# A change to a kernel

A Trainium2 kernel in Tile for eight cores. Each change is traced through the code before it is run; then its result is given, and at the end why.

## The inputs

From the reference program:

~~~python
kernel_name = 'mk_adaln_ffn_d1_seqx_r8_1d7a0b'
~~~

The reference program's inputs, by name, type and shape, before any split over the cores:

~~~text
x: bfloat16 [8, 128, 256]
cond_2048: bfloat16 [8, 256]
L0_cond_Wq: bfloat16 [128, 128]
L0_cond_Wo: bfloat16 [128, 128]
L0_ffn_gate_w: bfloat16 [32, 256]
L0_ffn_w1: bfloat16 [32, 256, 176]
L0_ffn_w2: bfloat16 [32, 176, 256]
L0_ffn_w3: bfloat16 [32, 256, 176]
L0_ffn_sw1: bfloat16 [256, 352]
L0_ffn_sw2: bfloat16 [352, 256]
L0_ffn_sw3: bfloat16 [256, 352]
~~~

## The kernel

This version passes the check below.

~~~python
from contextlib import ExitStack
import ml_dtypes
import numpy as np
from concourse import bass, mybir
from concourse.libnrt import (
    PhysicalAddress,
    get_dma_mask_from_physical,
    logical_to_physical_core_id,
)
BF = mybir.dt.bfloat16
F32 = mybir.dt.float32
ACT = mybir.ActivationFunctionType
ALU = mybir.AluOpType
AX = mybir.AxisListType
POOL = mybir.EngineType.Pool
NEG = -1e30
SAFE = 240.0
def input_shard_spec():
    m = ("core_a", "core_b", "hbm")
    return {
        "x": (m, None, None),
        "cond_2048": (m, None),
        "L0_ffn_w1": ("hbm", None, None),
        "L0_ffn_w3": ("hbm", None, None),
        "L0_ffn_w2": (("core_b", "hbm"), None, None),
    }
def _phys(lg, node):
    return logical_to_physical_core_id(lg, node & 1, trn_type="TRN2")
def _sync(tc, a, b):
    tc.add_manual_dep(
        a.ins,
        b.ins.name,
        mybir.DependencyInfo(mybir.DependencyClass.Sync, mybir.DependencyReason.DATA),
        reason="order of loads",
    )
def kernel(tc, ins, outs):
    nc = tc.nc
    out = outs[0]
    x, cond = ins["x"], ins["cond_2048"]
    Wq, Wo = ins["L0_cond_Wq"], ins["L0_cond_Wo"]
    gw = ins["L0_ffn_gate_w"]
    w1, w2, w3 = ins["L0_ffn_w1"], ins["L0_ffn_w2"], ins["L0_ffn_w3"]
    sw1, sw2, sw3 = ins["L0_ffn_sw1"], ins["L0_ffn_sw2"], ins["L0_ffn_sw3"]
    lt = np.repeat(np.tril(np.ones((8, 8)), -1), 128, axis=1).astype(ml_dtypes.bfloat16)
    lt_d = nc.inline_tensor(lt, name="lt_d")
    with ExitStack() as st:
        cp = st.enter_context(tc.sbuf_pool(name="cp", bufs=1))
        wp = st.enter_context(tc.sbuf_pool(name="wp", bufs=1))
        wk = st.enter_context(tc.sbuf_pool(name="wk", bufs=3))
        pp = st.enter_context(tc.psum_pool(name="pp", bufs=1))
        def ring(shape, dt, name):
            return pp.tile(shape, dt, tag="r", name=name, bufs=6)
        x_sb = cp.tile([128, 256], BF, name="x_sb")
        wq_sb = cp.tile([128, 128], BF, name="wq_sb")
        wo_sb = cp.tile([128, 128], BF, name="wo_sb")
        mcol = cp.tile([128, 2], BF, name="mcol")
        mrow = cp.tile([1, 256], BF, name="mrow")
        gw_sb = cp.tile([32, 256], BF, name="gw_sb")
        lt_sb = cp.tile([1, 8, 128], BF, name="lt_sb")
        warm = cp.tile([1, 2], F32, name="warm")
        nc.sync.dma_start(out=wq_sb[:], in_=Wq[:, :])
        nc.sync.dma_start(out=x_sb[:], in_=x[0])
        nc.sync.dma_start(out=wo_sb[:], in_=Wo[:, :])
        ident = cp.tile([128, 128], BF, name="ident")
        tri = cp.tile([128, 128], BF, name="tri")
        ones = cp.tile([128, 128], BF, name="ones")
        wqT = cp.tile([128, 8, 32], BF, name="wqT")
        th = cp.tile([128, 32], F32, name="th")
        wqc = cp.tile([128, 128], BF, name="wqc")
        v_sb = cp.tile([128, 2, 8, 17], BF, name="v_sb")
        s1 = wp.tile([128, 2, 352], BF, name="s1")
        s3 = wp.tile([128, 2, 352], BF, name="s3")
        s2 = wp.tile([128, 3, 256], BF, name="s2")
        W1 = [wp.tile([128, 2, 8, 176], BF, name=f"w1_{b}") for b in range(4)]
        W3 = [wp.tile([128, 2, 8, 176], BF, name=f"w3_{b}") for b in range(4)]
        W2 = [wp.tile([128, 11, 256], BF, name=f"w2_{b}") for b in range(4)]
        S2 = wp.tile([128, 11, 256], BF, name="S2")
        ST = [wp.tile([128, 2, 2, 2, 2, 176], BF, name=f"st{b}") for b in range(4)]
        every = cp.tile([1, 8, 32], BF, name="every")
        yall = [cp.tile([128, 4, 256], BF, name=f"yall{g}") for g in range(2)]
        for g in range(2):
            nc.vector.memset(yall[g][:], 0.0)
        nc.gpsimd.memset(ones[:], 1.0)
        nc.gpsimd.dma_start(out=mcol[:], in_=cond[0].rearrange("(p j) -> p j", j=2))
        nc.gpsimd.affine_select(
            out=ident[:], in_=ones[:], pattern=[[-1, 128]], compare_op=ALU.is_equal,
            fill=0.0, base=0, channel_multiplier=1,
        )
        nc.gpsimd.dma_start(out=mrow[:], in_=cond[:, :])
        nc.gpsimd.dma_start(out=gw_sb[:], in_=gw[:, :])
        cc = st.enter_context(
            tc.collective(
                replica_groups=[list(range(8))],
                shared_outs=[every[:], yall[0][:], yall[1][:]] + [t[:] for t in W1 + W3 + W2],
                sems=16,
            )
        )
        landed = {}
        def load(key, out_, in_):
            d = nc.sync.dma_start(out=out_, in_=in_)
            done = list(landed.values())
            if len(done) >= 4:
                _sync(tc, d, done[-4])
            landed[key] = d
        def stage(b):
            for k, w in enumerate((w1, w3)):
                for q in range(2):
                    e0 = 8 * q + 2 * b
                    load(
                        (b, k, q),
                        ST[b][:, k, q],
                        w[e0 : e0 + 2].rearrange("e (p j) i -> p e (j i)", j=2),
                    )
        w2v = w2.rearrange("e i d -> (e i) d").rearrange("(p m) d -> p m d", m=11)
        stage(0)
        load("s1", s1[:], sw1[:, :].rearrange("(p j) i -> p j i", j=2))
        load("s3", s3[:], sw3[:, :].rearrange("(p j) i -> p j i", j=2))
        load("d0", S2[0:64], w2v[0:64])
        stage(1)
        stage(2)
        load("d1", S2[64:128], w2v[64:128])
        load("s2a", s2[:, 0:2], sw2[0:256].rearrange("(m p) d -> p m d", p=128))
        load("s2b", s2[0:96, 2], sw2[256:352])
        stage(3)
        cs, ls, ys = cc.sems[0], cc.sems[1], cc.sems[2:4]
        ws, vs = (cc.sems[4:8], cc.sems[8:12]), cc.sems[12:16]
        def to(arm, q):
            r = arm.logical % 8
            p = PhysicalAddress.from_phys(_phys(arm.logical - r + q, arm.node_id_4))
            return dict(rid=p.rid, pnc=p.pnc)
        def share(seq):
            for arm in tc.SwitchCoreId([POOL], n=256):
                r = arm.logical % 8
                z, q4 = r & 1, r & 3
                for kind, b in seq:
                    if kind == "d":
                        pieces = [
                            (
                                [bass.Src(S2[32 * b : 32 * b + 32])],
                                [
                                    bass.Dst(
                                        W2[b][32 * q4 : 32 * q4 + 32],
                                        write_sem=vs[b].sem,
                                        **to(arm, c),
                                    )
                                    for c in (r, r ^ 1, r ^ 2, r ^ 3)
                                ],
                            )
                        ]
                    else:
                        pieces = [
                            (
                                [bass.Src(ST[b][:, kind, q, e, j])],
                                [
                                    bass.Dst(
                                        (W1, W3)[kind][b][:, j, 4 * z + 2 * q + e],
                                        write_sem=ws[kind][b].sem,
                                        **to(arm, c),
                                    )
                                    for c in (r, r ^ 1)
                                ],
                            )
                            for q in range(2)
                            for e in range(2)
                            for j in range(2)
                        ]
                    cc.remote_dma_fused(
                        [bass.RemoteDMATransfer(pieces=pieces, dma_engine_mask=0xFFFF)],
                        local_sem=ls,
                    )
            for kind, b in seq:
                if kind == "d":
                    cc.wait_inc(vs[b], 64, acquire=[W2[b][:]])
                else:
                    cc.wait_inc(ws[kind][b], 32, acquire=[(W1, W3)[kind][b][:]])
        share([(0, 0)])
        share([(1, 0)])
        pid = nc.gpsimd.partition_id()
        nc.gpsimd.dma_start(
            out=lt_sb[:], in_=lt_d[bass.ds(pid, 1), :].rearrange("o (r p) -> o r p", p=128)
        )
        nc.gpsimd.affine_select(
            out=tri[:], in_=ones[:], pattern=[[1, 128]], compare_op=ALU.is_gt,
            fill=0.0, base=0, channel_multiplier=-1,
        )
        share([("d", 0), ("d", 1)])
        share([(0, 1)])
        share([(1, 1)])
        st.enter_context(
            tc.manual_schedule(
                engines={mybir.EngineType.PE, mybir.EngineType.Activation, mybir.EngineType.DVE}
            )
        )
        nc.vector.memset(warm[:], 0.0)
        nc.scalar.activation(warm[:], warm[:], ACT.Exp)
        nc.vector.memset(wqT[:], 0.0)
        def idle(n):
            for _ in range(n):
                nc.tensor.matmul(dm[:], lhsT=ident[:], rhs=ident[:], start=True, stop=True)
        qT = [cp.tile([128, 2, 128], BF, name=f"qT{u}") for u in range(2)]
        ctxT = cp.tile([128, 2, 128], BF, name="ctxT")
        cT = cp.tile([128, 2, 128], BF, name="cT")
        PA = cp.tile([128, 4, 2, 2, 128], BF, name="PA")
        PB = cp.tile([128, 4, 2, 128], BF, name="PB")
        PC = cp.tile([128, 4, 2, 128], BF, name="PC")
        woT = cp.tile([128, 128], BF, name="woT")
        gwT = cp.tile([128, 2, 32], BF, name="gwT")
        rec = cp.tile([128, 2, 8], F32, name="rec")
        ctxn = cp.tile([128, 2, 8, 16], BF, name="ctxn")
        nmrow = cp.tile([1, 256], BF, name="nmrow")
        xs = cp.tile([128, 1], F32, name="xs")
        xsb = cp.tile([128, 1], BF, name="xsb")
        sq = cp.tile([128, 16, 16], F32, name="sq")
        mb = cp.tile([128, 2, 128], F32, name="mb")
        sqh = cp.tile([128, 16], F32, name="sqh")
        sqm = cp.tile([128, 1], BF, name="sqm")
        big = cp.tile([1, 1], F32, name="big")
        flag = cp.tile([1, 1], mybir.dt.int32, name="flag")
        vmc = cp.tile([128, 1], BF, name="vmc")
        vw = cp.tile([1, 128], BF, name="vw")
        def small(shape, dt, name, tag="m"):
            return pp.tile(shape, dt, tag=tag, name=name)
        dm = small([128, 128], F32, "dm", "c")
        tp = ring([128, 128], BF, "tp")
        nc.tensor.transpose(tp[:], wq_sb[:], ident[:])
        nc.vector.tensor_copy(wqT[:, :, 0:16], tp[:].rearrange("p (h c) -> p h c", c=16))
        nc.scalar.copy(wqc[:], tp[:])
        for u in range(2):
            t = ring([128, 256], F32, "qp")
            nc.tensor.matmul(
                t[:],
                lhsT=wqT[:, 4 * u : 4 * u + 4, :].rearrange("p h c -> p (h c)"),
                rhs=x_sb[:].rearrange("d (p j) -> d j p", j=2),
                start=True,
                stop=True,
            )
            eng = nc.scalar.copy if u == 0 else nc.vector.tensor_copy
            eng(qT[u][:].rearrange("p j q -> p (j q)"), t[:])
        vp = ring([128, 2, 8, 16], F32, "vp")
        for t in range(2):
            nc.tensor.matmul(vp[:, t], lhsT=x_sb[:, t::2], rhs=wqc[:], start=True, stop=True)
        nc.scalar.activation(sq[:], vp[:].rearrange("p t h c -> p (t h) c"), ACT.Square)
        wop = small([128, 128], BF, "wop")
        nc.tensor.transpose(wop[:], wo_sb[:], ident[:])
        sA = [ring([128, 2, 256], F32, "sA") for _ in range(4)]
        for u in range(2):
            for i in range(4):
                nc.tensor.matmul(
                    sA[i][:, u],
                    lhsT=qT[u][32 * i : 32 * i + 32, 0],
                    rhs=qT[u][32 * i : 32 * i + 32].rearrange("p j q -> p (j q)"),
                    start=True,
                    stop=True,
                )
        for i in range(4):
            nc.scalar.activation(
                PA[:, i].rearrange("p u j q -> p u (j q)"), sA[i][:], ACT.Exp, scale=0.25
            )
        nc.vector.tensor_reduce(sqh[:], sq[:], AX.X, ALU.add)
        nc.vector.tensor_reduce(xs[:], x_sb[:], AX.X, ALU.add)
        nc.vector.tensor_reduce(sqm[:], sqh[:], AX.X, ALU.max)
        nc.vector.tensor_scalar_mul(xsb[:], xs[:], 1.0 / 256.0)
        sqp = ring([1, 128], F32, "sqp")
        nc.tensor.matmul(sqp[:], lhsT=sqm[:], rhs=ident[:], start=True, stop=True)
        vmp = ring([128, 1], F32, "vmp")
        nc.tensor.matmul(vmp[:], lhsT=wqc[:], rhs=xsb[:], start=True, stop=True)
        def values(t):
            nc.vector.tensor_scalar(
                v_sb[:, t, :, 0:16], vp[:, t], mcol[:, t : t + 1], None, ALU.mult
            )
            nc.vector.tensor_scalar(
                v_sb[:, t, :, 16:17],
                mcol[:, t : t + 1].unsqueeze(1).broadcast_to([128, 8, 1]),
                1e-30,
                None,
                ALU.max,
            )
        values(0)
        nc.vector.tensor_reduce(big[:], sqp[:], AX.X, ALU.max)
        values(1)
        nc.vector.tensor_scalar(flag[:], big[:], SAFE, None, ALU.is_gt)
        nc.vector.tensor_copy(woT[:], wop[:])
        nc.vector.tensor_copy(vmc[:], vmp[:])
        nc.vector.tensor_scalar(nmrow[:], mrow[:], -1.0, 1.0, ALU.mult, ALU.add)
        sB = [ring([128, 2, 128], F32, "sB") for _ in range(4)]
        def scores_b(ii):
            for u in range(2):
                for i in ii:
                    nc.tensor.matmul(
                        sB[i][:, u],
                        lhsT=qT[u][32 * i : 32 * i + 32, 1],
                        rhs=qT[u][32 * i : 32 * i + 32, 1],
                        start=True,
                        stop=True,
                    )
        def flip(pc, ii):
            for k, i in enumerate(ii):
                for u in range(2):
                    nc.tensor.transpose(pc[:, k, u], PA[:, i, u, 1], ident[:])
        def unload(pc, ii):
            n = len(ii)
            nc.vector.tensor_copy(PC[:, ii[0] : ii[0] + n], pc[:, 0:n])
        scores_b([0, 1])
        pc0 = small([128, 2, 2, 128], BF, "pc0")
        flip(pc0, [0, 1])
        unload(pc0, [0, 1])
        pc2 = ring([128, 1, 2, 128], BF, "pc2")
        flip(pc2, [2])
        scores_b([2, 3])
        for i in range(4):
            nc.scalar.activation(PB[:, i], sB[i][:], ACT.Exp, scale=0.25)
        pc3 = ring([128, 1, 2, 128], BF, "pc3")
        flip(pc3, [3])
        unsafe = nc.values_load(
            flag[:],
            engines=(
                mybir.EngineType.PE,
                mybir.EngineType.Activation,
                mybir.EngineType.DVE,
            ),
            skip_runtime_bounds_check_because="the flag is only compared with zero",
        )
        unload(pc2, [2])
        unload(pc3, [3])
        with tc.If(unsafe):
            negm = cp.tile([1, 2, 128], BF, name="negm")
            fm = cp.tile([128, 1], F32, name="fm")
            fp = cp.tile([128, 2, 128], BF, name="fp")
            nc.vector.tensor_scalar(
                negm[:], mrow[:].rearrange("o (p j) -> o j p", j=2), -4 * NEG, 4 * NEG,
                ALU.mult, ALU.add,
            )
            for j in range(2):
                for i in range(4):
                    for u in range(2):
                        fs = ring([128, 2, 128], F32, "fs")
                        nc.tensor.matmul(
                            fs[:],
                            lhsT=qT[u][32 * i : 32 * i + 32, j],
                            rhs=qT[u][32 * i : 32 * i + 32],
                            start=True,
                            stop=False,
                        )
                        nc.tensor.matmul(
                            fs[:], lhsT=ones[0:1, :], rhs=negm[:], start=False, stop=True
                        )
                        nc.vector.tensor_reduce(fm[:], fs[:], AX.XY, ALU.max)
                        nc.vector.tensor_scalar_mul(fm[:], fm[:], -0.25)
                        nc.scalar.activation(fp[:], fs[:], ACT.Exp, bias=fm[:], scale=0.25)
                        ft = ring([128, 2, 128], BF, "ft")
                        for kt in range(2):
                            nc.tensor.transpose(ft[:, kt], fp[:, kt], ident[:])
                        last = PC if j == 0 else PB
                        nc.vector.tensor_copy(PA[:, i, u, j], ft[:, 0])
                        nc.vector.tensor_copy(last[:, i, u], ft[:, 1])
        cps = [ring([128, 8, 32], F32, "cps0"), ring([128, 8, 32], F32, "cps1")]
        def context(j):
            for i in range(4):
                for u in range(2):
                    h = 4 * u + i
                    last = PC if j == 0 else PB
                    for kt, l in enumerate((PA[:, i, u, j], last[:, i, u])):
                        nc.tensor.matmul(
                            cps[j][:, h, 0:17],
                            lhsT=l,
                            rhs=v_sb[:, kt, h],
                            start=kt == 0,
                            stop=kt == 1,
                        )
        def normalize(j):
            nc.vector.reciprocal(rec[:, j], cps[j][:, :, 16])
            nc.vector.tensor_tensor(
                ctxn[:, j],
                cps[j][:, :, 0:16],
                rec[:, j].unsqueeze(2).broadcast_to([128, 8, 16]),
                ALU.mult,
            )
        def turn(j, copy):
            ctp = ring([128, 128], BF, "ctp")
            nc.tensor.transpose(ctp[:], ctxn[:, j].rearrange("p h c -> p (h c)"), ident[:])
            copy(ctxT[:, j], ctp[:])
        def project(j):
            cpj = ring([128, 128], F32, "cpj")
            nc.tensor.matmul(cpj[:], lhsT=ctxT[:, j], rhs=woT[:], start=True, stop=True)
            nc.vector.scalar_tensor_tensor(
                cT[:, j], cpj[:], mcol[:, j : j + 1], mb[:, j], ALU.mult, ALU.add
            )
        context(0)
        normalize(0)
        context(1)
        gwp = ring([128, 2, 32], BF, "gwp")
        for j in range(2):
            nc.tensor.transpose(gwp[:, j], gw_sb[:, j::2], ident[0:32, 0:32])
        vwp = ring([1, 128], F32, "vwp")
        nc.tensor.matmul(vwp[:], lhsT=vmc[:], rhs=woT[:], start=True, stop=True)
        turn(0, nc.scalar.copy)
        normalize(1)
        nc.vector.tensor_copy(vw[:], vwp[:])
        idle(3)
        turn(1, nc.scalar.copy)
        mbp = ring([128, 2, 128], F32, "mbp")
        for j in range(2):
            nc.tensor.matmul(mbp[:, j], lhsT=nmrow[:, j::2], rhs=vw[:], start=True, stop=True)
        nc.vector.tensor_copy(mb[:], mbp[:])
        project(0)
        nc.vector.tensor_copy(gwT[:], gwp[:])
        idle(4)
        nc.scalar.activation(warm[:], warm[:], ACT.Silu)
        project(1)
        groups = [(-1, [0, 1, 2])]
        for b in range(4):
            groups += [(b, [0, 1, 2, 3]), (b, [4, 5, 6, 7]), (b, [8, 9, 10])]
        H = {}
        def lhs_of(gi, w, m, j):
            b = groups[gi][0]
            if b < 0:
                nn = 96 if m == 2 else 128
                return (s1, s3)[w][:, j, 128 * m : 128 * m + nn], nn
            return (W1, W3)[w][b][:, j].rearrange("p e i -> p (e i)")[:, m::11], 128
        def up(gi, js, w):
            b, ms = groups[gi]
            if (gi, w) not in H:
                H[gi, w] = ring([128, 4, 128], F32, "hp")
            hp = H[gi, w]
            for j in js:
                for k, m in enumerate(ms):
                    lhs, nn = lhs_of(gi, w, m, j)
                    nc.tensor.matmul(
                        hp[0:nn, k],
                        lhsT=lhs,
                        rhs=cT[:, j],
                        start=j == 0 and k == 0,
                        stop=j == 1,
                        skip_group_check=True,
                    )
        HH = {}
        def act(gi):
            b, ms = groups[gi]
            n = len(ms)
            h1, h3 = H[gi, 0], H[gi, 1]
            sg = wk.tile([128, 4, 128], BF, tag="sg", name="sg")
            hh = wk.tile([128, 4, 128], BF, tag="hh", name="hh", bufs=13)
            cuts = [(slice(0, 128), slice(0, n))]
            if b < 0:
                cuts = [(slice(0, 128), slice(0, 2)), (slice(0, 96), slice(2, 3))]
            for sl, kk in cuts:
                nc.scalar.activation(sg[sl, kk], h1[sl, kk], ACT.Silu)
                nc.vector.tensor_mul(hh[sl, kk], sg[sl, kk], h3[sl, kk])
            HH[gi] = hh
        top = cp.tile([128, 8], F32, name="top")
        rep = cp.tile([128, 32], F32, name="rep")
        ex = cp.tile([128, 32], F32, name="ex")
        es_ = cp.tile([128, 1], F32, name="es_")
        mask = cp.tile([128, 32], BF, name="mask")
        cnt = cp.tile([1, 32], BF, name="cnt")
        gate = cp.tile([128, 32], BF, name="gate")
        keep = cp.tile([128, 32], F32, name="keep")
        G = cp.tile([128, 4, 128], BF, name="G")
        gexp = cp.tile([128, 4, 8, 16], BF, name="gexp")
        mine = cp.tile([128, 256], BF, name="mine")
        up(0, [0], 0)
        up(0, [0], 1)
        rl = small([128, 32], F32, "rl")
        for j in range(2):
            nc.tensor.matmul(rl[:], lhsT=cT[:, j], rhs=gwT[:, j], start=j == 0, stop=j == 1)
        up(0, [1], 0)
        up(0, [1], 1)
        up(1, [0], 0)
        nc.vector.max(out=top[:], in_=rl[:])
        nc.vector.tensor_scalar(th[:], rl[:], top[:, 0:1], 0.5, ALU.subtract, ALU.mult)
        nc.scalar.activation(th[:], th[:], ACT.Tanh)
        nc.vector.memset(top[:, 6:8], 3e38)
        nc.vector.match_replace(
            out=rep[:], in_to_replace=top[:], in_values=rl[:], imm_value=-3e38
        )
        nc.vector.tensor_tensor(mask[:], rep[:], rl[:], ALU.not_equal)
        ct_ps = small([1, 32], F32, "ct_ps")
        nc.tensor.matmul(ct_ps[:], lhsT=ones[:, 0:1], rhs=mask[:], start=True, stop=True)
        nc.vector.tensor_copy(cnt[:], ct_ps[:])
        up(1, [1], 0)
        up(1, [0, 1], 1)
        inc = cc.remote_dma_broadcast_einops(
            every[:], cnt[:], remote_sem=cs, repeat="R p f -> S p R f"
        )
        cc.wait_inc(cs, inc, acquire=[every[:]])
        share([(0, 2)])
        share([(1, 2)])
        share([("d", 2), ("d", 3)])
        share([(0, 3)])
        share([(1, 3)])
        for w in (0, 1):
            up(2, [0, 1], w)
        act(0)
        for w in (0, 1):
            up(3, [0, 1], w)
        act(1)
        nc.vector.tensor_scalar(rep[:], th[:], -1.0, 1.0, ALU.mult, ALU.add)
        nc.vector.reciprocal(rep[:], rep[:])
        nc.vector.scalar_tensor_tensor(ex[:], th[:], 1.0, rep[:], ALU.add, ALU.mult)
        nc.vector.tensor_reduce(es_[:], ex[:], AX.X, ALU.add)
        nc.vector.reciprocal(es_[:], es_[:])
        for w in (0, 1):
            up(4, [0, 1], w)
        act(2)
        yp = pp.tile([128, 256], F32, tag="c", name="yp")
        def weigh(gi):
            b, ms = groups[gi]
            n = len(ms)
            hh = HH[gi]
            if b >= 0:
                nc.vector.tensor_mul(
                    hh[:, :n], hh[:, :n], G[:, b].unsqueeze(1).broadcast_to([128, n, 128])
                )
        def down(gi):
            b, ms = groups[gi]
            hh, n = HH[gi], len(ms)
            for k, m in enumerate(ms):
                if b < 0:
                    nn = 96 if m == 2 else 128
                    l, r = hh[0:nn, k], s2[0:nn, m]
                else:
                    l, r = hh[:, k], W2[b][:, m]
                nc.tensor.matmul(
                    yp[:],
                    lhsT=l,
                    rhs=r,
                    start=False,
                    stop=gi == len(groups) - 1 and k == n - 1,
                )
        ps_ = small([128, 32], F32, "ps_")
        nc.tensor.matmul(ps_[:], lhsT=tri[:], rhs=mask[:], start=True, stop=False)
        act(3)
        for r in range(8):
            nc.tensor.matmul(
                ps_[:], lhsT=lt_sb[:, r], rhs=every[:, r], start=False, stop=r == 7
            )
        for w in (0, 1):
            up(5, [0, 1], w)
        nc.vector.scalar_tensor_tensor(keep[:], ps_[:], 256.0, mask[:], ALU.is_lt, ALU.mult)
        nc.vector.scalar_tensor_tensor(gate[:], ex[:], es_[:], keep[:], ALU.mult, ALU.mult)
        for e in range(2):
            nc.vector.tensor_copy(
                gexp[:, :, e::2],
                gate[:]
                .rearrange("p (q b e) -> p b q e", b=4, e=2)[:, :, :, e : e + 1]
                .broadcast_to([128, 4, 4, 16]),
            )
        act(4)
        gps = small([128, 4, 128], F32, "gps")
        for b in range(4):
            nc.tensor.matmul(
                gps[:, b],
                lhsT=gexp[:, b].rearrange("p e i -> p (e i)"),
                rhs=ident[:],
                start=True,
                stop=True,
            )
        nc.scalar.copy(G[:, 0:2], gps[:, 0:2])
        weigh(1)
        act(5)
        for w in (0, 1):
            up(6, [0, 1], w)
        nc.scalar.copy(G[:, 2:4], gps[:, 2:4])
        nc.tensor.matmul(yp[:], lhsT=ident[:], rhs=x_sb[:], start=True, stop=False)
        down(0)
        weigh(2)
        act(6)
        weigh(3)
        down(1)
        down(2)
        weigh(4)
        down(3)
        for gi in (7, 8, 9):
            for w in (0, 1):
                up(gi, [0, 1], w)
            if gi < 9:
                weigh(gi - 2)
            act(gi)
            down(gi - 3)
        for gi in (10, 11, 12):
            weigh(gi - 3)
            for w in (0, 1):
                up(gi, [0, 1], w)
            if gi == 12:
                weigh(10)
                weigh(11)
            act(gi)
            if gi == 10:
                down(7)
        weigh(12)
        for gi in (8, 9, 10, 11, 12):
            down(gi)
        nc.scalar.copy(mine[:], yp[:])
        for arm in tc.SwitchCoreId([POOL], n=256):
            r = arm.logical % 8
            dst = _phys(arm.logical - r, arm.node_id_4)
            p = PhysicalAddress.from_phys(dst)
            cc.remote_dma(
                yall[r // 4][:, r % 4],
                mine[:],
                remote_sem=ys[r // 4],
                pid=p.pnc,
                routing_id=p.rid,
                dma_engine_mask=get_dma_mask_from_physical(arm.pa.phys, dst),
            )
            if r == 0:
                for g in range(2):
                    tot = 0
                    for q in range(4 * g, 4 * g + 4):
                        ps = _phys(arm.logical + q, arm.node_id_4)
                        tot += bin(get_dma_mask_from_physical(ps, dst)).count("1")
                    cc.wait_inc(ys[g], tot, acquire=[yall[g][:]])
        ov = out.rearrange("r p f -> p r f")
        nc.sync.dma_start(out=ov[:, 0:4], in_=yall[0][:])
        nc.scalar.dma_start(out=ov[:, 4:8], in_=yall[1][:])
        cc.wait_inc(
            ls,
            192,
            acquire_for_writing=[S2[:]] + [t[:] for t in ST],
            block_collective=True,
        )
~~~

## The check

Each version is built for the chip and then run in the instruction-level simulator with its race detector on. The run must end, and the outputs must be finite and agree with the reference within bounds. A version can fail by a data race, a semaphore race, a deadlock, NaN or inf, wrong values, a read of memory that it has not written, or a refusal by the build. The simulator fills memory that was never written with NaN and refuses most reads of bytes that still belong to an earlier tile. Tile gives a tile its slot at its first write; tiles of one tag take their slots in the order in which the code first writes them, while other ready work may be reordered; a deadlock over slots is found when the kernel is built.

## Change 1, to the kernel above

~~~diff
--- before.py
+++ after.py
@@ -242,6 +242,7 @@
         nc.scalar.activation(sq[:], vp[:].rearrange("p t h c -> p (t h) c"), ACT.Square)
         wop = small([128, 128], BF, "wop")
         nc.tensor.transpose(wop[:], wo_sb[:], ident[:])
+        nc.scalar.copy(woT[:], wop[:])
         sA = [ring([128, 2, 256], F32, "sA") for _ in range(4)]
         for u in range(2):
             for i in range(4):
@@ -257,17 +258,15 @@
                 PA[:, i].rearrange("p u j q -> p u (j q)"), sA[i][:], ACT.Exp, scale=0.25
             )
         nc.vector.tensor_reduce(sqh[:], sq[:], AX.X, ALU.add)
-        nc.vector.tensor_reduce(xs[:], x_sb[:], AX.X, ALU.add)
         nc.vector.tensor_reduce(sqm[:], sqh[:], AX.X, ALU.max)
-        nc.vector.tensor_scalar_mul(xsb[:], xs[:], 1.0 / 256.0)
-        sqp = ring([1, 128], F32, "sqp")
+        sqp = small([1, 128], F32, "sqp")
         nc.tensor.matmul(sqp[:], lhsT=sqm[:], rhs=ident[:], start=True, stop=True)
-        vmp = ring([128, 1], F32, "vmp")
-        nc.tensor.matmul(vmp[:], lhsT=wqc[:], rhs=xsb[:], start=True, stop=True)
-        def values(t):
+        for t in range(2):
             nc.vector.tensor_scalar(
                 v_sb[:, t, :, 0:16], vp[:, t], mcol[:, t : t + 1], None, ALU.mult
             )
+        nc.vector.tensor_reduce(big[:], sqp[:], AX.X, ALU.max)
+        for t in range(2):
             nc.vector.tensor_scalar(
                 v_sb[:, t, :, 16:17],
                 mcol[:, t : t + 1].unsqueeze(1).broadcast_to([128, 8, 1]),
@@ -275,13 +274,10 @@
                 None,
                 ALU.max,
             )
-        values(0)
-        nc.vector.tensor_reduce(big[:], sqp[:], AX.X, ALU.max)
-        values(1)
         nc.vector.tensor_scalar(flag[:], big[:], SAFE, None, ALU.is_gt)
-        nc.vector.tensor_copy(woT[:], wop[:])
-        nc.vector.tensor_copy(vmc[:], vmp[:])
+        nc.vector.tensor_reduce(xs[:], x_sb[:], AX.X, ALU.add)
         nc.vector.tensor_scalar(nmrow[:], mrow[:], -1.0, 1.0, ALU.mult, ALU.add)
+        nc.vector.tensor_scalar_mul(xsb[:], xs[:], 1.0 / 256.0)
         sB = [ring([128, 2, 128], F32, "sB") for _ in range(4)]
         def scores_b(ii):
             for u in range(2):
@@ -304,13 +300,18 @@
         pc0 = small([128, 2, 2, 128], BF, "pc0")
         flip(pc0, [0, 1])
         unload(pc0, [0, 1])
+        vmp = ring([128, 1], F32, "vmp")
         pc2 = ring([128, 1, 2, 128], BF, "pc2")
         flip(pc2, [2])
+        nc.tensor.matmul(vmp[:], lhsT=wqc[:], rhs=xsb[:], start=True, stop=True)
+        nc.vector.tensor_copy(vmc[:], vmp[:])
         scores_b([2, 3])
         for i in range(4):
             nc.scalar.activation(PB[:, i], sB[i][:], ACT.Exp, scale=0.25)
         pc3 = ring([128, 1, 2, 128], BF, "pc3")
         flip(pc3, [3])
+        vwp = ring([1, 128], F32, "vwp")
+        nc.tensor.matmul(vwp[:], lhsT=vmc[:], rhs=woT[:], start=True, stop=True)
         unsafe = nc.values_load(
             flag[:],
             engines=(
@@ -353,6 +354,7 @@
                         last = PC if j == 0 else PB
                         nc.vector.tensor_copy(PA[:, i, u, j], ft[:, 0])
                         nc.vector.tensor_copy(last[:, i, u], ft[:, 1])
+        nc.vector.tensor_copy(vw[:], vwp[:])
         cps = [ring([128, 8, 32], F32, "cps0"), ring([128, 8, 32], F32, "cps1")]
         def context(j):
             for i in range(4):
@@ -391,17 +393,15 @@
         gwp = ring([128, 2, 32], BF, "gwp")
         for j in range(2):
             nc.tensor.transpose(gwp[:, j], gw_sb[:, j::2], ident[0:32, 0:32])
-        vwp = ring([1, 128], F32, "vwp")
-        nc.tensor.matmul(vwp[:], lhsT=vmc[:], rhs=woT[:], start=True, stop=True)
-        turn(0, nc.scalar.copy)
-        normalize(1)
-        nc.vector.tensor_copy(vw[:], vwp[:])
-        idle(3)
-        turn(1, nc.scalar.copy)
         mbp = ring([128, 2, 128], F32, "mbp")
         for j in range(2):
             nc.tensor.matmul(mbp[:, j], lhsT=nmrow[:, j::2], rhs=vw[:], start=True, stop=True)
+        turn(0, nc.scalar.copy)
+        normalize(1)
         nc.vector.tensor_copy(mb[:], mbp[:])
+        idle(3)
+        turn(1, nc.scalar.copy)
+        idle(2)
         project(0)
         nc.vector.tensor_copy(gwT[:], gwp[:])
         idle(4)
~~~

### Trace

1. Hunks in order.
- Hunk 1 adds `nc.scalar.copy(woT[:], wop[:])`: ACT reads PSUM tag "m" and writes SBUF `woT`.
- Hunk 2 moves `sqp` from tag "r" (6 slots) to tag "m" (1 slot), moves `xs`/`xsb` out, removes the early `vmp`, and splits `values` into two loops around `big`.
- Hunk 3 drops the DVE copies of `woT` and `vmc`, and puts `xs` and `xsb` after `flag`.
- Hunk 4 writes `vmp` after `pc2` and adds the `vmc` copy; `vwp` moves before `values_load`.
- Hunk 5 puts the `vw` copy after the If.
- Hunk 6 moves `mbp` before `turn(0)`, moves the `mb` copy, and adds `idle(2)`.

2. Does the one-slot tag "m" close into a cycle? Its write order is `wop`, `sqp`, `pc0`, `rl`. `wop` is now read only by the ACT copy, which sits after Square and before the four PA exps. PE issues `transpose(wop)` before the `sA` matmuls, so that copy waits on nothing from `sA`. `sqp` on PE follows the `sA` matmuls and needs `sqm`, which needs `sq` from ACT, issued earlier than the `woT` copy. `big` on DVE frees `sqp`; ahead of it stand `sqh`, `sqm` and two `vp` multiplies, whose inputs come earlier. `pc0` then takes the slot and `unload(pc0, [0, 1])` frees it. There is no cycle.

3. Tag "r", six slots, in first-write order. tp, qp0, qp1, vp, sA0, sA1 fill it. sA2 and sA3 take slots freed by tp (read by DVE `wqT`, ACT `wqc`) and by qp0 or qp1 (ACT, DVE). The added ACT copy stands after qT0, so it does not delay those frees. sB0 takes the remaining qp slot; sB1, pc2, vmp, sB2 and sB3 take vp and the four sA slots. The frees come from the two multiplies on vp and from PA exps 0 to 3. All those reads precede, on their engines, anything waiting for the sB tiles.

4. Can pc3 and vwp be the seventh and eighth live tiles, stuck? Live then are sB0, sB1, pc2, vmp, sB2, sB3. `tensor_copy(vmc[:], vmp[:])` precedes `values_load` on DVE and frees vmp; PE issued the vmp matmul before `scores_b([2, 3])`. PB exp 0 frees sB0, needing only the first score matmuls. Thus pc3 and vwp find slots. Even if vwp took pc2's slot, `unload(pc2, [2])` waits only on the earlier flip and on what stands ahead of it on DVE, such as the `vmc` copy. `vmp = ring(...)` stands above pc2's call but is written after it; a slot goes by first write, so the order stays consistent.

5. The If body now runs with vwp held. It needs one fs and one ft at a time, with five slots left. fs is freed by the reduce and exp, ft by two DVE copies. It writes PA, PB, PC, fm, fp and negm; vwp's bytes are in none of these. `tensor_copy(vw[:], vwp[:])` stands after the If, outside the conditional, so it runs on either path.

6. Are the moved reads preceded by writers? `vmp` reads `xsb`, written by `tensor_scalar_mul` ahead of `pc0` on DVE, from `xs` reduced just before. `vwp` reads `vmc` (DVE) and `woT` (ACT); both are written earlier in the code. `mbp` reads `nmrow` and `vw`. `project(0)` reads `mb`, copied on DVE after `normalize(1)` and before it, and `woT` remains unchanged. Both loops still fill columns 0:16 and 16:17 of `v_sb` for t = 0, 1, so `context` reads the full 17 columns.

7. After the If: cps0, cps1, gwp, mbp, ctp, ctp, cpj, cpj. PE runs both contexts, gwp, then mbp, which needs `nmrow` and the early `vw` copy. ctp0 needs `normalize(0)`, which reads cps0. cpj0 is the seventh tile; cps0, cps1 or mbp is free by then, none depending on cpj0. gwp is freed after `project(0)` by the `gwT` copy. `idle(2)` writes `dm`, in tag "c", before yp's first write; only PE touches it.

8. Legality and bits: the ACT read of bf16 PSUM into SBUF is allowed, since the PSUM page lets ScalarE read any dtype there. `sqp`, `vmp` and `vwp` are single matmuls with start=True in banks of their own, so no open group loses its bits. The narrow result tiles fit one bank. Collective waits and semaphore counts are untouched.

9. Forecast: the riskiest new access is vwp held across the If, closed by the unconditional `nc.vector.tensor_copy(vw[:], vwp[:])` and the five remaining slots. Values are algebraically the same. No fault was found, so a pass is expected.

Verdict before the run: it passes the check (chance of passing: 89 in 100).

### Result

The version deadlocked.

~~~text
concourse.bass_interp.DeadlockException: Deadlock detected!
Tile fs_1849 (needed by I-1844, BassTileConditionalBlock from kernel.py::326) is waiting for a slot of tag 'r' of pool 'pp' (bufs=6); only 1 of that tag's slots is held (by vwp_1835), but this control-flow block can't start until as many are free as its body uses.
If the tiles on a line above must be live at the same time, raise bufs= for their tag or give some of them another tag.
Core 0, ins I-2025, InstTensorCopy from kernel.py::357 deadlocked waiting for instruction I-1844, BassTileConditionalBlock from kernel.py::326 to start in instruction I-2025
Core 0, ins I-2028, InstMatmult from kernel.py::365 deadlocked waiting for instruction I-1858, InstTensorCopy from kernel.py::355 to complete in instruction I-2028
Core 0, ins I-2028, InstMatmult from kernel.py::365 deadlocked waiting for instruction I-1844, BassTileConditionalBlock from kernel.py::326 to start in instruction I-2028
Core 0, ins I-2028, InstMatmult from kernel.py::365 deadlocked waiting for instruction I-2021, InstMatmult from kernel.py::353 to start in instruction I-2028
Core 0, ins I-2029, InstMatmult from kernel.py::365 deadlocked waiting for instruction I-1859, InstTensorCopy from kernel.py::356 to complete in instruction I-2029
Core 0, ins I-2029, InstMatmult from kernel.py::365 deadlocked waiting for instruction I-2021, InstMatmult from kernel.py::353 to start in instruction I-2029
Core 0, ins I-2029, InstMatmult from kernel.py::365 deadlocked waiting for instruction I-2028, InstMatmult from kernel.py::365 to start in instruction I-2029
Core 0, ins I-2030, InstMatmult from kernel.py::365 deadlocked waiting for instruction I-1869, InstTensorCopy from kernel.py::355 to complete in instruction I-2030
Core 0, ins I-2030, InstMatmult from kernel.py::365 deadlocked waiting for instru
~~~

## Trying a fix

The block opened by `with tc.If(unsafe):` (I-1844) cannot start. Its body writes sixteen `fs` and sixteen `ft` tiles on tag 'r', so it uses all six slots and must find all six free; vwp_1835 holds one. The `vwp` matmul stands before the If, but its only reader, `nc.vector.tensor_copy(vw[:], vwp[:])` (I-2025, line 357), stands after it and waits for I-1844 to start. The block waits for that reader's release, which closes the cycle. Step 5 counted five slots as enough, but the demand is made at block entry. The diff's placement of the `vwp` matmul before the If, with the copy after it, set this off; the waits at line 365, where the message is cut, follow from it. The last read of `vwp` must precede the If. Moving only the copy keeps the early matmul; no other printed 'r' tile spans the block.

~~~diff
--- before.py
+++ after.py
@@ -324,4 +324,5 @@
         unload(pc2, [2])
         unload(pc3, [3])
+        nc.vector.tensor_copy(vw[:], vwp[:])
         with tc.If(unsafe):
             negm = cp.tile([1, 2, 128], BF, name="negm")
@@ -355,5 +356,4 @@
                         nc.vector.tensor_copy(PA[:, i, u, j], ft[:, 0])
                         nc.vector.tensor_copy(last[:, i, u], ft[:, 1])
-        nc.vector.tensor_copy(vw[:], vwp[:])
         cps = [ring([128, 8, 32], F32, "cps0"), ring([128, 8, 32], F32, "cps1")]
         def context(j):
~~~

`vwp` is now read before the If, like `pc2` and `pc3`, so all six slots can be free at entry. The copy waits only for a PE matmul on `vmc` and `woT`, both written earlier, and `vw` is untouched by the body. The remaining risk is a slot cycle after the If: `cps0`, `cps1`, `gwp`, `mbp` and two `ctp` fill six slots, and `cpj` takes one that a `normalize` call frees. No second fault is visible there. Chance of passing: 92 in 100.

The patched version passed the check.

The run confirms that the build orders the kernel and the outputs agree; nothing was run on a chip. The patch cures the fault for the check. It gives up only the place of the `vw` copy after the If. "The last read of `vwp` must precede the If" is too strong: `vwp` on another tag would also leave 'r' free. "The copy waits only for a PE matmul" omits `unload(pc3, [3])` ahead on DVE.

## Why change 1 failed

The rule comes from the message: the control-flow block "can't start until as many are free as its body uses". The builder takes the If as one unit and asks for its slots at entry, so it does not start with five free, although the body could recycle its tiles in five.

Before the change, `vwp` was written after the If, and every earlier "r" tile had its last read before it. That kept all six slots available to the same body.

On a chip. The build stops while the instructions are being ordered, so no program exists and nothing reaches a chip.

The trace in hindsight. Step 5 went wrong: "It needs one fs and one ft at a time, with five slots left." It assumed that slots inside the body recycle beside a tile live outside, as in straight-line code. It did not ask what the block needs before it starts.

The printed code shows the shape of the fault: `vwp` written above `tc.If(unsafe)`, its copy below it, and the same tag inside. Steps 5 and 9 took the copy's place after the If as a closing fact, and it is what makes the copy wait for the block. The rule about free slots at entry is the builder's, and the message states it; the code alone gives the body's tiles and `bufs=6`.

Step 9 repeats the error with "the five remaining slots". Step 2's order for tag "m" stops at `rl`; `ct_ps`, `ps_` and `gps` follow, without harm here. Step 4's count of six live tiles before `pc3` is right, but the check of live tiles had to go on to the entry of the If, where the patched version holds none of this tag.

To carry over. When a change leaves a tile that the body does not use written ahead of a `tc.If` and last read behind it, whichever of the two it moved, and `tc.manual_schedule` or a dependency keeps that read behind the block, count the tiles of that tag first written inside the body, up to `bufs`, and check that this many slots are free with the tile still held.
